# A change to a kernel

A Trainium2 kernel in raw Bass. Each change is traced through the code before it is run; then its result is given, and at the end why.

## The inputs

From the reference program:

~~~python
kernel_name = 'mk_prb_d1_jaxref_r8_70d9e1'
~~~

The reference program's inputs, by name, type and shape:

~~~text
L0_attn_hidden_states: float32 [1, 2048, 256]
L0_attn_Wq: float32 [256, 256]
L0_attn_bq: float32 [256]
L0_attn_Wk: float32 [256, 256]
L0_attn_bk: float32 [256]
L0_attn_Wv: float32 [256, 256]
L0_attn_bv: float32 [256]
L0_attn_Wo: float32 [256, 256]
L0_attn_bo: float32 [256]
L0_ffn_router_w: float32 [8, 256]
L0_ffn_gate_w: float32 [8, 176, 256]
L0_ffn_up_w: float32 [8, 176, 256]
L0_ffn_down_w: float32 [8, 256, 176]
~~~

## The kernel

This version passes the check below. Parts that the changes do not touch are left out, as marked.

~~~python
from contextlib import ExitStack
import concourse.bass as bass
from concourse import mybir
ALU = mybir.AluOpType
ACT = mybir.ActivationFunctionType
AX = mybir.AxisListType
F32 = mybir.dt.float32
BF16 = mybir.dt.bfloat16
F16 = mybir.dt.float16
I32 = mybir.dt.int32
U32 = mybir.dt.uint32
P = 128
S, HID, HEADS = 2048, 256, 16
DH = HID // HEADS
NT = S // P
HC = HID // P
START = -(-S // 10)
RECENT = S // 4
NK = START + RECENT
E, I = 8, 176
IH = I // 2
EPS = 1e-5
SCALE = DH ** -0.5
NSLOT = NT + E - 1
QB = 512
NQB = S // QB
CHUNKS = [(0, P, 0), (P, START - P, 1)] + [
    (START + P * j, P, (S - RECENT) // P + j) for j in range(RECENT // P)]
NCH = len(CHUNKS)
KR = 6 * DH
KM = KR + 2
UNITS = NCH * NQB
RING = 3
VW = 32
CW = 32
LOADS = 6 * 16
ORDER = 2 * ("MSSMSSMP" + "MSSMSSMP" + "MSSMSSP")
assert (ORDER.count("S"), ORDER.count("M"), ORDER.count("P")) == (UNITS, NT, NCH)
ROUNDS = (HEADS - 4) // RING
XR = 4
EARLY_MAX = 6 * 512
EARLY_TILES = [(0, t) for t in range(NT)] + [(1, t) for t in range(NT // 2)]
TURN_AT = 16
EARLY_AT = {8: (None, 0), 9: (None, 1)}
EARLY_AT.update({9 + n: (2 * n, 2 * n + 1) for n in range(1, 3 * NT // 4)})
assert sorted(n for pair in EARLY_AT.values() for n in pair if n is not None) == list(range(len(EARLY_TILES)))
C_ID, C_TRI, C_ONE, C_CNT = 0, P, 2 * P, 3 * P
C_REV = C_CNT + NT
C_SLOT = C_REV + E
C_END = C_SLOT + NSLOT
def layer(nc, x_d, wqk_d, wv_d, wo_d, bqk_d, bvo_d, rt_d, gu_d, dn_d, tab_d, const_d,
          q_dram, k_dram, o_dram, sum_dram, recip_dram, sorted_dram, y_dram, out_d):
    with ExitStack() as ctx:
        def sb(name, shape, dt=F32):
            return ctx.enter_context(nc.sbuf_tensor(name, shape, dt))
        def sem(name):
            return ctx.enter_context(nc.semaphore(name))
        x_sb = sb("x_sb", [P, NT, HID])
        xn = sb("xn", [P, NT, HID])
        y_tok = xn
        xnT = sb("xnT", [P, HC, S])
        attnT = xnT
        tab = sb("tab", [P, 2, S])
        wqk = sb("wqk", [P, 4, HC * HID])
        wv = sb("wv", [P, HC * HID])
        wo = sb("wo", [P, HC * HID])
        rt = sb("rt", [P, HC * VW])
        bqk = sb("bqk", [P, 2 * HC])
        bvo = sb("bvo", [P, 2 * HID])
# ... lines 70 to 73 left out
        rot = probs[:, :, :].rearrange("p r (a n) -> p r a n", a=4)
        recips = tab
        q_op = [sb(f"q_op{n}", [KM, S], BF16) for n in range(RING)]
        k_op = [sb(f"k_op{n}", [KM, NK], BF16) for n in range(RING)]
        v_all = sb("v_all", [P, HEADS * NCH * VW])
        v_op = [sb(f"v_op{n}", [P, NCH * VW]) for n in range(RING)]
        o_st = [sb(f"o_st{n}", [P, QB]) for n in range(RING)]
        sum_c = sb("sum_c", [P, RING, NT])
        recip_c = sb("recip_c", [P, RING, NT])
        parts = sb("parts", [P, 2, 3, 2, QB], BF16)
        hidT_1 = sb("hidT_1", [IH, 2 * P])
        stats = sb("stats", [P, NT, 6])
# ... lines 86 to 124 left out
        last_recip = o_st[1]
# ... lines 126 to 129 left out
        lane = v_op[2][:].bitcast(I32)[:, 0:P]
        lane16 = o_st[2][:].bitcast(F16)[:, 2 * P:3 * P]
        prob = [probs[:, 0, :], dn[:, 0:S], probs[:, 1, :], probs[:, 2, :],
                wqk[:].rearrange("p w n -> p (w n)"), gu[:, 0:S]]
        ps = ctx.enter_context(nc.psum_tensor("ps", [P, 8 * 512], F32))
        def bank(n):
            return ps[:, 512 * n:512 * n + 512]
        turned_neg = ps[0:2 * NT, 2048 - P // 2:2048].bitcast(BF16)
        early_turned_neg = ps[0:2 * NT, 4096 - P // 2:4096].bitcast(BF16)
        slot_sums = bank(1)[:, 0:NSLOT]
        ident, tri, ones = (const[:, c:c + P] for c in (C_ID, C_TRI, C_ONE))
        x_in = [sem(f"x_in{g}") for g in range(4)]
        x_first = sem("x_first")
        const_in, wqk_in, tab_in = sem("const_in"), sem("wqk_in"), sem("tab_in")
        wv_in, rt_in, expert_w_in, wo_in = (sem(n) for n in ("wv_in", "rt_in", "expert_w_in", "wo_in"))
        dve_step = sem("dve_step")
        var_ready, std_ready, xn_ready = sem("var_ready"), sem("std_ready"), sem("xn_ready")
# ... lines 147 to 158 left out
        parts_stored = [sem(f"parts_stored{n}") for n in range(2)]
        v_in_psum, v_read = sem("v_in_psum"), sem("v_read")
        ones_ready, id16_ready, iota_ready = sem("ones_ready"), sem("id16_ready"), sem("iota_ready")
        lane_ready, slot_ready, slots_summed, token_ready = (
            sem(n) for n in ("lane_ready", "slot_ready", "slots_summed", "token_ready"))
        xn_stored, residual_ready, expert_ready = sem("xn_stored"), sem("residual_ready"), sem("expert_ready")
        xs_in = [sem(f"xs_in{n}") for n in range(XR)]
        ys_stored = [sem(f"ys_stored{n}") for n in range(XR)]
        xs_turned, xsT_ready, gu_done, tanh_done, half_done, hid_done = (
            sem(n) for n in ("xs_turned", "xsT_ready", "gu_done", "tanh_done", "half_done", "hid_done"))
        hid_turned, hidT_ready, down_done, ys_ready = (
            sem(n) for n in ("hid_turned", "hidT_ready", "down_done", "ys_ready"))
        gathered = sem("gathered")
        qk_loaded, v_loaded = sem("qk_loaded"), sem("v_loaded")
        q_late = [sem(f"q_late{b}") for b in range(1, NQB)]
        max_scored, max_reduced = sem("max_scored"), sem("max_reduced")
        neg_hi, neg_ready, neg_turned, neg_copied, neg_loaded = (
            sem(n) for n in ("neg_hi", "neg_ready", "neg_turned", "neg_copied", "neg_loaded"))
        scored, exp_done, pv_done, o_copied, o_stored = (
            sem(n) for n in ("scored", "exp_done", "pv_done", "o_copied", "o_stored"))
        attn_in = [sem(f"attn_in{n}") for n in range(3)]
        last_in = [sem(f"last_in{b}") for b in range(NQB)]
        last_inverted = sem("last_inverted")
        sum_stored, sum_in, recip_done, recip_stored = (
            sem(n) for n in ("sum_stored", "sum_in", "recip_done", "recip_stored"))
        attn_ready, out_proj, y_added, out_ready, out_stored = (
            sem(n) for n in ("attn_ready", "out_proj", "y_added", "out_ready", "out_stored"))
        PROJ = [(0, 0, START, 0), (0, S - RECENT, RECENT, START)] + [
            (1, QB * b, QB, QB * b) for b in range(NQB)]
        NPROJ = len(PROJ)
        LAST = NPROJ - 1
        ROT_SLOT = (2, 1, 2, 1, 2, 1)
        def proj_bank(u, odd):
            at, n = 512 * (2 * odd if u == 0 else 6 + odd), PROJ[u][2]
            return ps[:, at:at + n]
        V_ORDER = (4, 5, 0, 1, 2, 3)
        def v_bank(c):
            at = 512 * (4, 4, 5, 5, 3, 3)[c] + HID * (c % 2)
            return ps[0:CHUNKS[c][1], at:at + HID]
        def rot_of(u, first):
            r, n = ROT_SLOT[u], PROJ[u][2]
            return rot[:, r, first:4:2, 0:n]
        block = ctx.enter_context(nc.Block())
        @block.sync
        def _(sp):
            xv = x_d.rearrange("(t p) d -> p t d", p=P)
            sp.dma_start(x_sb[:, 0:2, :], xv[:, 0:2, :]).then_inc(x_first, 16)
            for g in range(4):
                t0 = 4 * g if g else 2
                sp.dma_start(x_sb[:, t0:4 * g + 4, :], xv[:, t0:4 * g + 4, :]).then_inc(x_in[g], 16)
                if g == 1:
# ... lines 210 to 216 left out
            def store_part(u, part):
                is_q, t0, n, c0 = PROJ[u]
                sp.wait_ge((hi_ready, mid_ready, lo_ready)[part], u + 1)
                dst = (q_dram if is_q else k_dram)[part, :, c0:c0 + n].rearrange("(p two) n -> p two n", two=2)
                sp.dma_start(dst, parts[:, u % 2, part, :, 0:n]).then_inc(parts_stored[u % 2], 16)
            nv = xn_dram.rearrange("(t p) d -> p t d", p=P)
# ... lines 223 to 229 left out
            sp.dma_start(dn[80:IH, :], dn_d[80:IH, :]).then_inc(expert_w_in, 16)
            sp.dma_start(wo[:], wo_d).then_inc(wo_in, 16)
            def load_q(h, slot, part, c0=0, c1=S, done=qk_loaded):
                row, times = ((0, 3), (3, 2), (5, 1))[part]
                sp.dma_start(q_op[slot][DH * row:DH * (row + times), c0:c1],
                             q_dram[part:part + 1, bass.ds(h * DH, DH), c0:c1].rearrange("a d n -> d a n"
                                                                                     ).broadcast_to([DH, times, c1 - c0])
                             ).then_inc(done, 16)
            def load_k(h, slot, part):
                row, parts_of = ((0, 3), (3, 2), (5, 1))[part]
                sp.dma_start(k_op[slot][DH * row:DH * (row + parts_of), :],
                             k_dram[0:parts_of, bass.ds(h * DH, DH), :].rearrange("c d n -> d c n")
                             ).then_inc(qk_loaded, 16)
            def load_head(h, slot):
                for part in range(3):
                    load_q(h, slot, part)
                    load_k(h, slot, part)
            def store_ys(t):
                sp.wait_ge(ys_ready, t + 1)
                sp.dma_start(y_dram[t * P:t * P + P, :], ys[t % XR][:]).then_inc(ys_stored[t % XR], 16)
            def load_q_block(b, done):
                for part in range(3):
                    load_q(0, 0, part, QB * b, QB * b + QB, done)
            for u, part in ((0, 0), (0, 1), (0, 2), (1, 0)):
                store_part(u, part)
            STORE_AT = {2 * n: ((n, 1), (n, 2)) for n in range(1, NPROJ)}
# ... lines 256 to 280 left out
            def load_neg(h, slot):
                sp.wait_ge(neg_copied, h + 1)
                sp.dma_start(q_op[slot][KR:KM, :].rearrange("s (t p) -> s t p", p=P),
                             neg_row[:, slot, :]).then_inc(neg_loaded, 16)
            def store_o(h, slot):
                sp.wait_ge(o_copied, h + 1)
                sp.dma_start(sum_dram[bass.ds(h, 1), :].rearrange("a (b n) -> (a b) n", b=NQB),
                             o_st[slot][DH:P:VW, :]).then_inc(sum_stored, 16)
                for b in range(NQB):
                    sp.dma_start(o_dram[bass.ds(h * DH, DH), QB * b:QB * b + QB],
                                 o_st[slot][VW * b:VW * b + DH, :]).then_inc(o_stored, 16)
                sp.wait_ge(sum_stored, (h + 1) * 16)
                sp.dma_start(sum_c[:, slot, :], sum_dram[bass.ds(h, 1), :].rearrange("a (p f) -> (a p) f", p=P)
                             ).then_inc(sum_in, 16)
            def store_recip(h, slot):
                sp.wait_ge(recip_done, h + 1)
                sp.dma_start(recip_dram[bass.ds(h, 1), :].rearrange("a (p f) -> (a p) f", p=P),
                             recip_c[:, slot, :]).then_inc(recip_stored, 16)
            def head_step(h, k, first=False, load=True, turn=True):
                if load:
                    if not first:
                        sp.wait_ge(scored, h * UNITS)
                    load_head(h + 2, (k + 2) % RING)
                if not first:
                    store_o(h - 1, (k - 1) % RING)
                if turn:
                    load_neg(h + 1, (k + 1) % RING)
                if not first:
                    store_recip(h - 1, (k - 1) % RING)
            def load_attn(h0, h1, done):
                m, p0, p1 = h0 * DH // P, h0 * DH % P, (h1 - 1) * DH % P + DH
                sp.wait_ge(o_stored, 16 * NQB * h1)
                sp.dma_start(attnT[p0:p1, m, :], o_dram[h0 * DH:h1 * DH, :]).then_inc(done, 16)
                sp.wait_ge(recip_stored, 16 * h1)
                for h in range(h0, h1):
                    sp.dma_start(recips[h * DH % P:h * DH % P + DH, m, :],
                                 recip_dram[h:h + 1, :].broadcast_to([DH, S])).then_inc(done, 16)
            load_neg(0, 0)
            for t in range(NSLOT - 2, NSLOT):
                store_ys(t)
            head_step(0, 0, first=True)
            head_step(1, 1)
            with sp.Fori(0, ROUNDS) as i:
                for j in range(RING):
                    head_step(i * RING + 2 + j, (2 + j) % RING)
            load_attn(0, HEADS // 2, attn_in[0])
            head_step(14, 2, load=False)
            load_attn(HEADS // 2, HEADS - 2, attn_in[1])
            head_step(15, 0, load=False, turn=False)
            load_attn(HEADS - 2, HEADS - 1, attn_in[2])
            sp.wait_ge(o_copied, HEADS)
            for b in range(NQB):
                sp.dma_start(attnT[P - DH:P, HC - 1, QB * b:QB * b + QB],
                             o_st[0][VW * b:VW * b + DH, :]).then_inc(last_in[b], 16)
            sp.wait_ge(last_inverted, 1)
            for b in range(NQB):
                sp.dma_start(recips[P - DH:P, HC - 1, QB * b:QB * b + QB],
                             last_recip[VW * b + DH:VW * b + 2 * DH, :]).then_inc(last_in[b], 16)
            ov = out_d.rearrange("(t p) d -> p t d", p=P)
            for pair in range(NT // 2):
                sp.wait_ge(out_ready, pair + 1)
                sp.dma_start(ov[:, 2 * pair:2 * pair + 2, :], x_sb[:, 2 * pair:2 * pair + 2, :]
                             ).then_inc(out_stored, 16)
            sp.wait_ge(out_stored, 16 * (NT // 2))
        @block.gpsimd
        def _(pool):
            for n in range(RING):
                pool.memset(k_op[n][KR:KM, :], 1.0).then_inc(ones_ready, 1)
                pool.wait_ge(ones_ready, n + 1)
            pool.iota(lane, [[1, P]], base=0, channel_multiplier=0).then_inc(iota_ready, 1)
            pool.wait_ge(iota_ready, 1)
            pool.iota(token_id[:], [[P, NT]], base=0, channel_multiplier=1).then_inc(iota_ready, 1)
            pool.wait_ge(iota_ready, 2)
            pool.tensor_copy(lane16, lane).then_inc(iota_ready, 1)
            pool.wait_ge(iota_ready, 3)
            pool.memset(v_all[:], 1.0).then_inc(ones_ready, 1)
            pool.wait_ge(ones_ready, RING + 1)
            def gather(t):
                if t >= XR:
                    pool.wait_ge(xs_turned, t - XR + 1)
                pool.indirect_dma_start(
                    out=xs[t % XR], out_offset=None, in_=xn_dram,
                    in_offset=bass.IndirectOffsetOnAxis(ap=token_of[:, t:t + 1], axis=0)
                ).then_inc(xs_in[t % XR], 16)
            def copy_v(h, slot):
                pool.tensor_copy(v_op[slot][:], v_all[:, bass.ds(h * (NCH * VW), NCH * VW)]
                                 ).then_inc(v_loaded, 1)
            pool.wait_ge(xn_stored, 16 * 4)
            pool.wait_ge(token_ready, 1)
            for t in range(NSLOT):
                gather(t)
                if t == 6:
                    pool.wait_ge(v_read, NCH)
                    for h in range(RING):
                        copy_v(h, h)
            pool.wait_ge(route_ready, 1)
            for n in range(XR):
                pool.wait_ge(ys_stored[n], 16 * len(range(n, NSLOT, XR)))
            pool.wait_ge(wv_in, 32)
            def gather_result(t):
                pool.indirect_dma_start(
                    out=y_tok[:, t, :], out_offset=None, in_=y_dram,
                    in_offset=bass.IndirectOffsetOnAxis(ap=row_of[:, t:t + 1], axis=0)
                ).then_inc(gathered, 16)
                pool.tensor_tensor(x_sb[:, t, :], x_sb[:, t, :], bvo[:, HID:2 * HID], ALU.add
                                   ).then_inc(residual_ready, 1)
            for h in range(RING, HEADS):
                pool.wait_ge(pv_done, (h - 2) * NCH)
                copy_v(h, h % RING)
                for t in range(2 * (h - RING), min(2 * (h - RING) + 2, NT)):
                    gather_result(t)
        @block.tensor
        def _(pe):
            def turn_pair(pair):
                b = pair % 4
                if pair >= 4:
                    pe.wait_ge(xnT_ready, pair - 3)
                if pair % 2 == 0 or pair == NT // 2 - 1:
                    pe.wait_ge(xn_ready, pair // 2 + 1)
                else:
                    pe.wait_ge(xn_on_act, pair // 2 + 1)
                for m in range(HC):
                    for j in range(2):
# ... lines 404 to 406 left out
            def logits_part(b, m):
                return pe.matmul(bank(4)[VW * b:VW * b + VW, :], rt[:, VW * m:VW * m + VW],
                                 xnT[:, m, QB * b:QB * b + QB], start=m == 0, stop=m == HC - 1)
# ... lines 410 to 428 left out
            def project_v(c):
                rows, tile = CHUNKS[c][1:]
                for m in range(HC):
                    ins = pe.matmul(v_bank(c), xnT[:, m, P * tile:P * tile + rows],
                                    wv[:, HID * m:HID * m + HID], start=m == 0, stop=m == HC - 1)
                ins.then_inc(v_in_psum, 1)
            def project(u, odds=(0, 1)):
                is_q, t0, n, _ = PROJ[u]
                for odd in odds:
                    if u >= 2:
                        pe.wait_ge(proj_read, 2 * (u - 1) + odd + 1)
                    for m in range(HC):
                        ins = pe.matmul(proj_bank(u, odd),
                                        wqk[:, is_q, HID * m + P * odd:HID * m + P * odd + P],
                                        xnT[:, m, t0:t0 + n], start=m == 0, stop=m == HC - 1)
                    ins.then_inc(proj_ready, 1)
# ... lines 445 to 450 left out
            pe.matmul(bank(7)[:, NT * E:2 * NT * E], ones, upto[:], start=True, stop=True,
                      skip_group_check=True).then_inc(rank_ready, 1)
            pe.wait_ge(wv_in, 32)
            for c in V_ORDER[:2]:
# ... lines 455 to 466 left out
            def turn_rows(t):
                slot = t % XR
                pe.wait_ge(xs_in[slot], (t // XR + 1) * 16)
                if t > 0:
                    pe.wait_ge(xsT_ready, t)
                for m in range(HC):
                    ins = pe.transpose(bank(2)[:, P * m:P * m + P], xs[slot][:, P * m:P * m + P], ident)
                ins.then_inc(xs_turned, 1)
            expert_of = {}
            def load_expert(t):
                expert_of[t] = pe.value_load(expert[0:1, bass.ds(t, 1)], min_val=0, max_val=E - 1)
            def gate_up(t, b, free=True):
                e = expert_of[t]
                pe.wait_ge(xsT_ready, t + 1)
                if free:
                    pe.wait_ge(hid_done, t - 1)
                for m in range(HC):
                    ins = pe.matmul(bank(b)[:, 0:2 * I], xsT[b][:, P * m:P * m + P],
                                    gu[:, bass.ds(e * (HC * 2 * I) + 2 * I * m, 2 * I)],
                                    start=m == 0, stop=m == HC - 1)
                ins.then_inc(gu_done, 1)
            def down(t, b, free=True):
                e = expert_of.pop(t)
                pe.wait_ge(hidT_ready, t + 1)
                if free:
                    pe.wait_ge(ys_ready, t - 1)
                else:
                    pe.wait_ge(v_read, 4 + 2 * t)
                for m in range(2):
                    ins = pe.matmul(bank(4 + b)[:, 0:HID], hidT[b][:, P * m:P * m + P],
                                    dn[:, bass.ds(e * (2 * HID) + HID * m, HID)],
                                    start=m == 0, stop=m == 1)
                ins.then_inc(down_done, 1)
            def turn_hidden(t, b):
                pe.wait_ge(hid_done, t + 1)
                if t > 0:
                    pe.wait_ge(hidT_ready, t)
                else:
                    pe.wait_ge(v_read, 2)
                for m in range(2):
                    ins = pe.transpose(bank(3)[0:IH, P * m:P * m + P], hid[b][:, IH * m:IH * m + IH], ident)
                ins.then_inc(hid_turned, 1)
            def early_max_tile(n):
                h, t = EARLY_TILES[n]
                if n:
                    pe.wait_ge(max_reduced, n)
                if n == NT:
                    pe.wait_ge(qk_loaded, 2 * LOADS)
                    pe.wait_ge(neg_copied, 1)
                if h == 0 and t in (4, 8, 12):
                    pe.wait_ge(q_late[t // 4 - 1], 3 * 16)
# ... lines 518 to 521 left out
            def max_tile(h, t, slot):
                pe.wait_ge(max_reduced, h * NT + t - 1)
                at = 1024 * (t % 2)
                if t == 3:
                    pe.wait_ge(neg_copied, h)
                if t == 1:
                    turn_neg(h - 1, (slot - 1) % RING)
                for c0, n in ((0, 512), (512, NK - 512)):
                    for r in range(0, P, CW):
                        ins = pe.matmul(ps[r:r + CW, at + c0:at + c0 + n],
                                        q_op[slot][0:KR, P * t + r:P * t + r + CW],
                                        k_op[slot][0:KR, c0:c0 + n], start=True, stop=True)
                ins.then_inc(max_scored, 1)
            def turn_neg(h, slot, into=turned_neg):
                pe.wait_ge(neg_ready, h + 1)
                pe.transpose(into, neg[:, slot, :], id16[:]).then_inc(neg_turned, 1)
# ... lines 538 to 561 left out
            PROJECT_IN = {0: (2, 1), 1: (3, 0), 2: (3, 1), 3: (4, 0), 4: (4, 1), 5: (LAST, 0), 6: (LAST, 1)}
            pe.wait_ge(proj_read, 2)
            pe.wait_ge(expert_ready, 1)
            load_expert(0)
            turn_rows(0)
            project(2, (0,))
            pe.wait_ge(expert_w_in, 48)
            for s in range(NSLOT + 2):
                expert_step(s)
            def pv(h, c, slot, head0=False):
                rows = CHUNKS[c][1]
                pe.wait_ge(exp_done, h * UNITS + NQB * (c + 1))
                if c == 0:
                    pe.wait_ge(v_loaded, h + 1)
                    if not head0:
                        pe.wait_ge(o_copied, h)
                for b in range(NQB):
                    ins = pe.matmul(bank(7)[VW * b:VW * b + VW, :], v_op[slot][0:rows, VW * c:VW * c + VW],
                                    prob[c][0:rows, QB * b:QB * b + QB],
                                    start=c == 0, stop=c == NCH - 1)
                ins.then_inc(pv_done, 1)
            def head_step(h, k, first=False, rest_of_next=True, start_after=True):
                u = j = p = 0
                for what in ORDER:
                    if what == "S":
                        c, b = divmod(u, NQB)
                        c0, rows, _ = CHUNKS[c]
                        if not (first and u < RING):
                            pe.wait_ge(exp_done, h * UNITS + u - (RING - 1))
                        if u == 0:
                            pe.wait_ge(neg_loaded, (h + 1) * 16)
                        for r in range(0, rows, CW):
                            w = min(CW, rows - r)
                            ins = pe.matmul(bank(4 + u % RING)[r:r + w, :], k_op[k][:, c0 + r:c0 + r + w],
                                            q_op[k][:, QB * b:QB * b + QB], start=True, stop=True)
                        ins.then_inc(scored, 1)
                        u += 1
                    elif what == "M":
                        if j < NT // 2 and rest_of_next:
                            max_tile(h + 1, NT // 2 + j, (k + 1) % RING)
                        if j >= NT // 2 and start_after:
                            if j == NT // 2:
                                pe.wait_ge(qk_loaded, (h + 3) * LOADS)
                            max_tile(h + 2, j - NT // 2, (k + 2) % RING)
                        if j == NT // 2 + 1 and rest_of_next and not start_after:
                            pe.wait_ge(max_reduced, (h + 2) * NT)
                            turn_neg(h + 1, (k + 1) % RING)
                        j += 1
                    else:
                        if p > 0:
                            pv(h, p - 1, k, first)
                        elif not first:
                            pv(h - 1, NCH - 1, (k - 1) % RING)
                        p += 1
            pe.wait_ge(ones_ready, RING + 1)
            pe.wait_ge(hidT_ready, NSLOT)
            pe.wait_ge(ys_ready, NSLOT)
            head_step(0, 0, first=True)
            head_step(1, 1)
            for h in range(2, HEADS - 2):
                head_step(h, h % RING)
            head_step(14, 2, start_after=False)
            head_step(15, 0, rest_of_next=False, start_after=False)
            pv(15, NCH - 1, 0)
            def out_tile(t, m):
                pe.wait_ge(attn_ready, NQB * m + t // 4 + 1)
                ins = pe.matmul(ps[:, HID * t:HID * t + HID], attnT[:, m, P * t:P * t + P],
                                wo[:, HID * m:HID * m + HID], start=m == 0 and t % 2 == 0,
                                stop=m == HC - 1, skip_group_check=True)
                if m == HC - 1 and t % 2 == 1:
                    ins.then_inc(out_proj, 1)
            pe.wait_ge(wo_in, 16)
            pe.wait_ge(neg_copied, HEADS)
            for m in range(HC):
                for t in range(NT):
                    if m == 0 and t == NT // 2:
                        pe.wait_ge(exp_done, HEADS * UNITS)
                        pe.wait_ge(o_copied, HEADS)
                    out_tile(t, m)
        @block.vector
        def _(dve):
            steps = [0]
            def step(ins):
                steps[0] += 1
                ins.then_inc(dve_step, 1)
            def settle():
                dve.wait_ge(dve_step, steps[0])
            def moments(g):
                for t in range(4 * g, 4 * g + 4):
                    if t == 0:
                        dve.wait_ge(x_first, 16)
                    elif t == 2 or t % 4 == 0:
                        dve.wait_ge(x_in[g], 16)
                    step(dve.bn_stats(stats[:, t, :], x_sb[:, t, :]))
                settle()
                for t in range(4 * g, 4 * g + 4):
                    step(dve.bn_aggr(mv[:, t, :], stats[:, t, :]))
                settle()
                dve.tensor_scalar(var[:, 4 * g:4 * g + 4], mv[:, 4 * g:4 * g + 4, 1], EPS, None,
                                  ALU.add).then_inc(var_ready, 1)
            def normalize(g):
                dve.wait_ge(std_ready, g + 1)
                step(dve.reciprocal(rstd[:, 4 * g:4 * g + 4], std[:, 4 * g:4 * g + 4]))
                settle()
                dve.scalar_tensor_tensor(shift[:, 4 * g:4 * g + 4], mv[:, 4 * g:4 * g + 4, 0], -1.0,
                                         rstd[:, 4 * g:4 * g + 4], ALU.mult, ALU.mult).then_inc(scale_ready, 1)
                for t in range(4 * g, 4 * g + (2 if g < 3 else 4)):
                    ins = dve.tensor_scalar(xn[:, t, :], x_sb[:, t, :], mv[:, t, 0:1], rstd[:, t:t + 1],
                                            ALU.subtract, ALU.mult)
                ins.then_inc(xn_ready, 1)
            step(dve.memset(tiles_upto[:], 0.0))
# ... lines 673 to 684 left out
            dve.wait_ge(xT_in_psum, NT // 2)
            dve.tensor_copy(xnT[:, :, S - 2 * P:S], bank(3).rearrange("p (m n) -> p m n", m=HC)
                            ).then_inc(last_xnT_ready, 1)
            def over_tokens(ap):
                return ap.rearrange("p (a e) -> p a e", a=1).broadcast_to([P, NT, E])
            def over_experts(ap):
                return ap.rearrange("p (t a) -> p t a", a=1).broadcast_to([P, NT, E])
# ... lines 692 to 707 left out
            dve.wait_ge(hot_ready, 1)
            dve.tensor_tensor_scan(upto[:], later[:], hot[:], 0.0, ALU.mult, ALU.add).then_inc(upto_ready, 1)
            step(dve.tensor_scalar(te["gone"][:], by_token[0], -3.0e38, None, ALU.mult))
            settle()
# ... lines 712 to 739 left out
                def over_slots(ap):
                    return ap.rearrange("p (t a) -> p t a", a=1).broadcast_to([P, NT, NSLOT])
# ... lines 742 to 753 left out
            def second_best():
                step(dve.tensor_reduce(tk["second"][:], te["rest"][:], AX.X, ALU.max))
                settle()
                dve.tensor_tensor(tk["gap"][:], tk["second"][:], tk["top"][:], ALU.subtract
                                  ).then_inc(gap_ready, 1)
            def copy_token_of():
                dve.wait_ge(slots_summed, 1)
                dve.tensor_copy(token_of[:], slot_sums).then_inc(token_ready, 1)
            def experts():
                ends = tiles_upto[:, 1:E].rearrange("p (a e) -> p a e", a=1)
                step(dve.tensor_tensor(
                    past[:], ends.broadcast_to([P, NSLOT, E - 1]),
                    const[:, C_SLOT:C_SLOT + NSLOT].rearrange("p (s a) -> p s a", a=1
                                                              ).broadcast_to([P, NSLOT, E - 1]), ALU.is_le))
                settle()
                step(dve.tensor_reduce(expert_f[:], past[:], AX.X, ALU.add))
                settle()
                dve.tensor_copy(expert[:], expert_f[:]).then_inc(expert_ready, 1)
            def weights():
                dve.wait_ge(ratio_ready, 1)
                step(dve.tensor_scalar(tk["denom"][:], tk["ratio"][:], 1.0, None, ALU.add))
                settle()
                step(dve.reciprocal(tk["weight"][:], tk["denom"][:]))
            def over_odds(u, fn):
                t0, n = PROJ[u][1:3]
                return tab[:, fn:fn + 1, t0:t0 + n].broadcast_to([P, 2, n])
            def times_cos(u):
                dve.wait_ge(proj_read, 2 * (u + 1))
                dve.tensor_tensor(rot_of(u, 0), rot_of(u, 1), over_odds(u, 0), ALU.mult).then_inc(cos_ready, 1)
            def times_sin(u):
                dve.wait_ge(cos_ready, u + 1)
                dve.tensor_tensor(rot_of(u, 1), rot_of(u, 1), over_odds(u, 1), ALU.mult).then_inc(sin_ready, 1)
            def turn(u):
                n, r = PROJ[u][2], ROT_SLOT[u]
                dve.wait_ge(sin_ready, u + 1)
                dve.tensor_tensor(rot[:, r, 0, 0:n], rot[:, r, 0, 0:n], rot[:, r, 3, 0:n], ALU.subtract
                                  ).then_inc(turned_ready, 1)
                dve.tensor_tensor(rot[:, r, 2, 0:n], rot[:, r, 2, 0:n], rot[:, r, 1, 0:n], ALU.add
                                  ).then_inc(turned_ready, 1)
            def rest(u):
                n = PROJ[u][2]
                dve.wait_ge(turned_ready, 2 * (u + 1))
                dve.wait_ge(hi_ready, u + 1)
                dve.tensor_tensor(rot_of(u, 1), rot_of(u, 0), parts[:, u % 2, 0, :, 0:n],
                                  ALU.subtract).then_inc(rest_ready, 1)
            def lowest(u):
                n = PROJ[u][2]
                dve.wait_ge(mid_ready, u + 1)
                dve.tensor_tensor(parts[:, u % 2, 2, :, 0:n], rot_of(u, 1), parts[:, u % 2, 1, :, 0:n],
                                  ALU.subtract).then_inc(lo_ready, 1)
            v_view = v_all[:].rearrange("p (h c w) -> p h c w", h=HEADS, c=NCH)
            def add_bv(n):
                c = V_ORDER[n]
                rows = CHUNKS[c][1]
                dve.wait_ge(v_in_psum, n // 2 * 2 + 2)
                dve.tensor_tensor(v_view[0:rows, :, c, 0:DH], v_bank(c).rearrange("p (h d) -> p h d", h=HEADS),
                                  bvo[0:rows, 0:HID].rearrange("p (h d) -> p h d", h=HEADS),
                                  ALU.add).then_inc(v_read, 1)
# ... lines 812 to 829 left out
            def early_reduce_tile(n):
                h, t = EARLY_TILES[n]
                dve.wait_ge(max_scored, n + 1)
                dve.tensor_reduce(mx[:, h, t:t + 1], ps[:, EARLY_MAX:EARLY_MAX + NK], AX.X, ALU.max
                                  ).then_inc(max_reduced, 1)
            def reduce_tile(h, t, slot):
                dve.wait_ge(max_scored, h * NT + t + 1)
                at = 1024 * (t % 2)
                dve.tensor_reduce(mx[:, slot, t:t + 1], ps[:, at:at + NK], AX.X, ALU.max
                                  ).then_inc(max_reduced, 1)
            def negate(h, slot):
                dve.wait_ge(max_reduced, (h + 1) * NT)
                dve.tensor_scalar(neg[:, slot, 0:NT], mx[:, slot, :], -1.0, None, ALU.mult
                                  ).then_inc(neg_hi, 1)
                dve.wait_ge(neg_hi, h + 1)
                dve.scalar_tensor_tensor(neg[:, slot, NT:2 * NT], mx[:, slot, :], -1.0,
                                         neg[:, slot, 0:NT], ALU.mult, ALU.subtract
                                         ).then_inc(neg_ready, 1)
            def copy_neg(h, slot, early=False, early0=False):
                dve.wait_ge(neg_turned, h + 1)
                if not early:
                    dve.wait_ge(neg_loaded, (h - 2) * 16)
                dve.tensor_copy(neg_row[:, slot, :], early_turned_neg if early0 else turned_neg
                                ).then_inc(neg_copied, 1)
            def expert_step(s):
                b = s % 2
# ... lines 856 to 888 left out
            def invert(h, slot):
                dve.wait_ge(sum_in, (h + 1) * 16)
                if not (isinstance(h, int) and h == 0):
                    dve.wait_ge(recip_stored, h * 16)
                dve.reciprocal(recip_c[:, slot, :], sum_c[:, slot, :]).then_inc(recip_done, 1)
            def head_step(h, k, rest_of_next=True, start_after=True, early=False):
                if rest_of_next:
                    for t in range(NT // 2, NT):
                        reduce_tile(h + 1, t, (k + 1) % RING)
                    negate(h + 1, (k + 1) % RING)
                if start_after:
                    for t in range(2):
                        reduce_tile(h + 2, t, (k + 2) % RING)
                if rest_of_next:
                    copy_neg(h + 1, (k + 1) % RING, early)
                if start_after:
                    for t in range(2, NT // 2):
                        reduce_tile(h + 2, t, (k + 2) % RING)
                if not (isinstance(h, int) and h == 0):
                    invert(h - 1, (k - 1) % RING)
            head_step(0, 0, early=True)
            head_step(1, 1, early=True)
            with dve.Fori(0, ROUNDS) as i:
                for j in range(RING):
                    head_step(i * RING + 2 + j, (2 + j) % RING)
            head_step(14, 2, start_after=False)
            def divide(m, p0, p1, b, done=None):
                rows = slice(p0, p1)
                cols = slice(QB * b, QB * b + QB)
                ins = dve.tensor_tensor(attnT[rows, m, cols], attnT[rows, m, cols], recips[rows, m, cols],
                                        ALU.mult)
                if done is not None:
                    ins.then_inc(done, 1)
            dve.wait_ge(attn_in[0], 16 * (1 + HEADS // 2))
            for b in range(NQB):
                divide(0, 0, P, b, attn_ready)
            dve.wait_ge(residual_ready, NT)
            dve.wait_ge(gathered, 16 * NT)
            for t in range(NT):
                dve.scalar_tensor_tensor(x_sb[:, t, :], y_tok[:, t, :], tk["weight"][:, t:t + 1],
                                         x_sb[:, t, :], ALU.mult, ALU.add).then_inc(y_added, 1)
            invert(14, 2)
            dve.wait_ge(attn_in[1], 16 * (1 + HEADS // 2 - 2))
            for b in range(NQB):
                divide(1, 0, P - 2 * DH, b)
            dve.wait_ge(o_copied, HEADS)
            dve.wait_ge(o_stored, 16 * NQB * (HEADS - 2))
            dve.reciprocal(last_recip[:], o_st[0][:]).then_inc(last_inverted, 1)
            dve.wait_ge(attn_in[2], 32)
            for b in range(NQB):
                dve.wait_ge(last_in[b], 32)
                divide(1, P - 2 * DH, P, b, attn_ready)
            dve.wait_ge(y_added, NT)
            for pair in range(NT // 2):
                dve.wait_ge(out_proj, pair + 1)
                both = x_sb[:, 2 * pair:2 * pair + 2, :].rearrange("p t d -> p (t d)")
                dve.tensor_tensor(both, bank(pair), both, ALU.add).then_inc(out_ready, 1)
        @block.scalar
        def _(act):
            def root(g):
                act.wait_ge(var_ready, g + 1)
                act.activation(std[:, 4 * g:4 * g + 4], var[:, 4 * g:4 * g + 4], ACT.Sqrt
                               ).then_inc(std_ready, 1)
            def copy_xT(pair):
                act.wait_ge(xT_in_psum, pair + 1)
                act.copy(xnT[:, :, 2 * P * pair:2 * P * pair + 2 * P],
                         bank(pair % 4).rearrange("p (m n) -> p m n", m=HC)).then_inc(xnT_ready, 1)
            def normalize(g):
                act.wait_ge(scale_ready, g + 1)
                for t in range(4 * g + 2, 4 * g + 4):
                    ins = act.activation(xn[:, t, :], x_sb[:, t, :], ACT.Identity, bias=shift[:, t:t + 1],
                                         scale=rstd[:, t:t + 1])
                ins.then_inc(xn_on_act, 1)
            root(0)
            for g in range(1, 4):
                root(g)
# ... lines 965 to 968 left out
            act.wait_ge(logits_T_ready, 1)
            act.copy(logits_T[:], bank(4)).then_inc(logits_T_copied, 1)
            act.wait_ge(wqk_in, 32)
            def biased(u, odd):
                is_q, _, n, _ = PROJ[u]
                col = HC * is_q + odd
                act.wait_ge(proj_ready, 2 * u + odd + 1)
                if u >= 2:
                    act.wait_ge(lo_ready, u - 1)
                act.activation(rot[:, ROT_SLOT[u], 1 + 2 * odd, 0:n], proj_bank(u, odd), ACT.Identity,
                               bias=bqk[:, col:col + 1], scale=1.0).then_inc(proj_read, 1)
            def highest(u):
                n = PROJ[u][2]
                act.wait_ge(turned_ready, 2 * (u + 1))
                if u >= 2:
                    act.wait_ge(parts_stored[u % 2], 48 * (u // 2))
                act.copy(parts[:, u % 2, 0, :, 0:n], rot_of(u, 0)).then_inc(hi_ready, 1)
            def middle(u):
                n = PROJ[u][2]
                act.wait_ge(rest_ready, u + 1)
                act.copy(parts[:, u % 2, 1, :, 0:n], rot_of(u, 1)).then_inc(mid_ready, 1)
            def copy_rows(t):
                b = t % 2
                act.wait_ge(xs_turned, t + 1)
                if t >= 2:
                    act.wait_ge(gu_done, t - 1)
                act.copy(xsT[b], bank(2)[:, 0:HC * P]).then_inc(xsT_ready, 1)
            def copy_hidden(t):
                act.wait_ge(hid_turned, t + 1)
                if t >= 2:
                    act.wait_ge(down_done, t - 1)
                act.copy(hidT[t % 2], bank(3)[0:IH, 0:2 * P]).then_inc(hidT_ready, 1)
            BIASED_AT = {2 * n: n + 2 for n in range(LAST - 1)}
            HIGH_AT = {2 * n + 1: n + 1 for n in range(LAST)}
            MID_AT = {2 * n: n for n in range(NPROJ)}
            def expert_step(s):
                b = s % 2
                if s < NSLOT:
                    act.wait_ge(gu_done, s + 1)
                    if s >= 2:
                        act.wait_ge(half_done, s - 1)
                    act.activation(th[b], bank(b)[:, 0:I], ACT.Tanh, scale=0.5).then_inc(tanh_done, 1)
                if s + 1 < NSLOT:
                    copy_rows(s + 1)
                if s in MID_AT:
                    middle(MID_AT[s])
                if s >= 2:
                    slot = (s - 2) % XR
                    act.wait_ge(down_done, s - 1)
                    if s - 2 >= XR:
                        act.wait_ge(ys_stored[slot], (s - 2) // XR * 16)
                    act.copy(ys[slot][:], bank(4 + b)[:, 0:HID]).then_inc(ys_ready, 1)
                if 1 <= s <= NSLOT:
                    copy_hidden(s - 1)
# ... lines 1023 to 1034 left out
            for s in range(NSLOT + 2):
                expert_step(s)
            def copy_o(h, slot):
                act.wait_ge(pv_done, (h + 1) * NCH)
                if not (isinstance(h, int) and h == 0):
                    act.wait_ge(o_stored, h * (16 * NQB))
                act.copy(o_st[slot][:], bank(7)).then_inc(o_copied, 1)
            def head_step(h, k, first=False):
                for u in range(UNITS):
                    c, b = divmod(u, NQB)
                    rows = CHUNKS[c][1]
                    if b == 0 and not first:
                        act.wait_ge(pv_done, h * NCH + (c + 1 - NCH))
                    act.wait_ge(scored, h * UNITS + u + 1)
                    act.activation(prob[c][0:rows, QB * b:QB * b + QB], bank(4 + u % RING)[0:rows, :],
                                   ACT.Exp, scale=SCALE).then_inc(exp_done, 1)
                    if u == NQB and not first:
                        copy_o(h - 1, (k - 1) % RING)
            head_step(0, 0, first=True)
            head_step(1, 1)
            with act.Fori(0, ROUNDS) as i:
                for j in range(RING):
                    head_step(i * RING + 2 + j, (2 + j) % RING)
            for h in (14, 15):
                head_step(h, h % RING)
            copy_o(HEADS - 1, 0)
def _tables():
    import numpy as np
    f = np.float32
    theta = f(1.0) / np.power(f(10000.0), np.arange(0, DH, 2, dtype=f) / f(DH))
    angle = np.arange(S, dtype=f)[:, None] * theta[None, :]
    sin, cos = np.sin(angle).T, np.cos(angle).T
    tab = np.stack([np.tile(cos, (P // (DH // 2), 1)), np.tile(sin, (P // (DH // 2), 1))], axis=1)
    const = np.zeros((P, C_END), f)
    const[:, C_ID:C_ID + P] = np.eye(P)
    const[:, C_TRI:C_TRI + P] = np.triu(np.ones((P, P)), 1)
    const[:, C_ONE:C_ONE + P] = 1.0
    const[:, C_CNT:C_CNT + NT] = P * np.arange(NT)
    const[:, C_REV:C_REV + E] = E - np.arange(E)
    const[:, C_SLOT:C_SLOT + NSLOT] = np.arange(NSLOT)
    return np.ascontiguousarray(tab.reshape(P, 2 * S), f), const
def kernel(L0_attn_hidden_states, L0_attn_Wq, L0_attn_bq, L0_attn_Wk, L0_attn_bk, L0_attn_Wv, L0_attn_bv,
           L0_attn_Wo, L0_attn_bo, L0_ffn_router_w, L0_ffn_gate_w, L0_ffn_up_w, L0_ffn_down_w):
    import numpy as np
    import concourse.bacc as bacc
    from concourse.bass_utils import run_bass_kernel_spmd
    split = np.arange(HID).reshape(-1, 2).T.reshape(-1)
    def turned(w):
        w = np.asarray(w)
        return w.T.reshape(HC, P, -1).transpose(1, 0, 2).reshape(P, -1)
    def column(b):
        return np.asarray(b).reshape(HC, P).T
    wk, wq, bk, bq = (np.asarray(a) for a in (L0_attn_Wk, L0_attn_Wq, L0_attn_bk, L0_attn_bq))
    gate_up = np.concatenate([np.asarray(L0_ffn_gate_w), np.asarray(L0_ffn_up_w)], axis=1)
# ... lines 1089 to 1091 left out
    arrays = {
        "x": np.asarray(L0_attn_hidden_states).reshape(S, HID),
        "wqk": np.concatenate([turned(wk[split]), turned(wq[split])], axis=1),
        "wv": turned(L0_attn_Wv),
        "wo": turned(L0_attn_Wo),
        "bqk": np.concatenate([column(bk[split]), column(bq[split])], axis=1),
        "bvo": np.concatenate([np.asarray(L0_attn_bv), np.asarray(L0_attn_bo)]).reshape(1, 2 * HID),
        "rt": np.pad(turned(L0_ffn_router_w).reshape(P, HC, E), ((0, 0), (0, 0), (0, VW - E))).reshape(P, -1),
        "gu": gate_up,
        "dn": down.reshape(IH, -1),
# ... lines 1102 to 1106 left out
    ins = [nc.dram_tensor(n, a.shape, F32, kind="ExternalInput").ap() for n, a in arrays.items()]
    scratch = [nc.dram_tensor(n, shape, dt, kind="Internal").ap() for n, shape, dt in (
        ("q_parts", (3, HID, S), BF16), ("k_parts", (3, HID, NK), BF16),
        ("attn_out", (HID, S), F32), ("softmax_sums", (HEADS, S), F32),
        ("softmax_recips", (HEADS, S), F32), ("sorted_rows", (NSLOT * P, HID), F32),
        ("sorted_results", (NSLOT * P, HID), F32))]
    out = nc.dram_tensor("out", (S, HID), F32, kind="ExternalOutput").ap()
# ... lines 1114 to 1117 left out
~~~

## The check

Each version is built for the chip and then run in the instruction-level simulator with its race detector on. The run must end, and the outputs must be finite and agree with the reference within bounds. A version can fail by a data race, a semaphore race, a deadlock, NaN or inf, wrong values, a read of memory that it has not written, or a refusal by the build. The simulator fills memory that was never written with NaN and refuses most reads of bytes that still belong to an earlier tile. The race detector takes semaphore waits and drains, with what follows from them, as order. Queue order serves between TensorE's matmuls and transposes, except in the row-tile case below; on another engine it does not order a compute instruction's write after an earlier compute instruction's read, whatever the distance. It also counts as data races, when nothing orders them, two engines on one PSUM bank and 32-partition quadrant, reads included; two matmuls from different row tiles of one tiling mode into one bank and quadrant; and two Pool instructions in which different Q7 cores both read or both write the same 16 partitions, the cores being counted from each operand's start partition. A wait on an engine's compute instruction covers its earlier compute instructions. Most reads of SBUF or PSUM bytes last written under another tensor's name are refused, padding included.

## Change 1, to the kernel above

~~~diff
--- before.py
+++ after.py
@@ -37,6 +37,9 @@
 ORDER = 2 * ("MSSMSSMP" + "MSSMSSMP" + "MSSMSSP")
 assert (ORDER.count("S"), ORDER.count("M"), ORDER.count("P")) == (UNITS, NT, NCH)
 ROUNDS = (HEADS - 4) // RING
+EARLY_OUT = 4 * 2
+OUT_SLOTS = {6 + n: n for n in range(EARLY_OUT)}
+PAIRS = [2 * b + half for half in range(2) for b in range(NQB)]
 XR = 4
 EARLY_MAX = 6 * 512
 EARLY_TILES = [(0, t) for t in range(NT)] + [(1, t) for t in range(NT // 2)]
@@ -177,7 +180,8 @@
         scored, exp_done, pv_done, o_copied, o_stored = (
             sem(n) for n in ("scored", "exp_done", "pv_done", "o_copied", "o_stored"))
         attn_in = [sem(f"attn_in{n}") for n in range(3)]
-        last_in = [sem(f"last_in{b}") for b in range(NQB)]
+        last_copied, last_o_in = sem("last_copied"), sem("last_o_in")
+        last_recip_in = [sem(f"last_recip_in{n}") for n in range(2)]
         last_inverted = sem("last_inverted")
         sum_stored, sum_in, recip_done, recip_stored = (
             sem(n) for n in ("sum_stored", "sum_in", "recip_done", "recip_stored"))
@@ -328,17 +332,20 @@
             load_attn(HEADS // 2, HEADS - 2, attn_in[1])
             head_step(15, 0, load=False, turn=False)
             load_attn(HEADS - 2, HEADS - 1, attn_in[2])
-            sp.wait_ge(o_copied, HEADS)
+            sp.wait_ge(last_copied, 2)
             for b in range(NQB):
                 sp.dma_start(attnT[P - DH:P, HC - 1, QB * b:QB * b + QB],
-                             o_st[0][VW * b:VW * b + DH, :]).then_inc(last_in[b], 16)
-            sp.wait_ge(last_inverted, 1)
-            for b in range(NQB):
-                sp.dma_start(recips[P - DH:P, HC - 1, QB * b:QB * b + QB],
-                             last_recip[VW * b + DH:VW * b + 2 * DH, :]).then_inc(last_in[b], 16)
+                             o_st[0][VW * b:VW * b + DH, :]).then_inc(last_o_in, 16)
+            for half in range(2):
+                sp.wait_ge(last_inverted, half + 1)
+                c0 = QB // 2 * half
+                for b in range(NQB):
+                    sp.dma_start(recips[P - DH:P, HC - 1, QB * b + c0:QB * b + c0 + QB // 2],
+                                 last_recip[VW * b + DH:VW * b + 2 * DH, c0:c0 + QB // 2]
+                                 ).then_inc(last_recip_in[half], 16)
             ov = out_d.rearrange("(t p) d -> p t d", p=P)
-            for pair in range(NT // 2):
-                sp.wait_ge(out_ready, pair + 1)
+            for n, pair in enumerate(PAIRS):
+                sp.wait_ge(out_ready, n + 1)
                 sp.dma_start(ov[:, 2 * pair:2 * pair + 2, :], x_sb[:, 2 * pair:2 * pair + 2, :]
                              ).then_inc(out_stored, 16)
             sp.wait_ge(out_stored, 16 * (NT // 2))
@@ -580,6 +587,11 @@
                                     prob[c][0:rows, QB * b:QB * b + QB],
                                     start=c == 0, stop=c == NCH - 1)
                 ins.then_inc(pv_done, 1)
+            def out_tile(t, m):
+                pe.wait_ge(attn_ready, NQB if m else t // 4 + 1)
+                return pe.matmul(ps[:, HID * t:HID * t + HID], attnT[:, m, P * t:P * t + P],
+                                 wo[:, HID * m:HID * m + HID], start=m == 0 and t % 2 == 0,
+                                 stop=m == HC - 1, skip_group_check=True)
             def head_step(h, k, first=False, rest_of_next=True, start_after=True):
                 u = j = p = 0
                 for what in ORDER:
@@ -603,6 +615,12 @@
                             if j == NT // 2:
                                 pe.wait_ge(qk_loaded, (h + 3) * LOADS)
                             max_tile(h + 2, j - NT // 2, (k + 2) % RING)
+                        if h == HEADS - 1 and j in OUT_SLOTS:
+                            if OUT_SLOTS[j] == 0:
+                                pe.wait_ge(wo_in, 16)
+                                pe.wait_ge(neg_copied, HEADS)
+                                pe.wait_ge(max_reduced, HEADS * NT)
+                            out_tile(OUT_SLOTS[j], 0)
                         if j == NT // 2 + 1 and rest_of_next and not start_after:
                             pe.wait_ge(max_reduced, (h + 2) * NT)
                             turn_neg(h + 1, (k + 1) % RING)
@@ -623,21 +641,16 @@
             head_step(14, 2, start_after=False)
             head_step(15, 0, rest_of_next=False, start_after=False)
             pv(15, NCH - 1, 0)
-            def out_tile(t, m):
-                pe.wait_ge(attn_ready, NQB * m + t // 4 + 1)
-                ins = pe.matmul(ps[:, HID * t:HID * t + HID], attnT[:, m, P * t:P * t + P],
-                                wo[:, HID * m:HID * m + HID], start=m == 0 and t % 2 == 0,
-                                stop=m == HC - 1, skip_group_check=True)
-                if m == HC - 1 and t % 2 == 1:
-                    ins.then_inc(out_proj, 1)
-            pe.wait_ge(wo_in, 16)
-            pe.wait_ge(neg_copied, HEADS)
-            for m in range(HC):
-                for t in range(NT):
-                    if m == 0 and t == NT // 2:
-                        pe.wait_ge(exp_done, HEADS * UNITS)
-                        pe.wait_ge(o_copied, HEADS)
-                    out_tile(t, m)
+            pe.wait_ge(exp_done, HEADS * UNITS)
+            for t in range(EARLY_OUT, NT):
+                if t == NT - 2:
+                    pe.wait_ge(last_copied, 2)
+                out_tile(t, 0)
+            for n, pair in enumerate(PAIRS):
+                pe.wait_ge(attn_ready, NQB + n + 1)
+                for t in (2 * pair, 2 * pair + 1):
+                    ins = out_tile(t, 1)
+                ins.then_inc(out_proj, 1)
         @block.vector
         def _(dve):
             steps = [0]
@@ -931,16 +944,22 @@
             dve.wait_ge(attn_in[1], 16 * (1 + HEADS // 2 - 2))
             for b in range(NQB):
                 divide(1, 0, P - 2 * DH, b)
-            dve.wait_ge(o_copied, HEADS)
             dve.wait_ge(o_stored, 16 * NQB * (HEADS - 2))
-            dve.reciprocal(last_recip[:], o_st[0][:]).then_inc(last_inverted, 1)
+            for half in range(2):
+                dve.wait_ge(last_copied, half + 1)
+                cols = slice(QB // 2 * half, QB // 2 * half + QB // 2)
+                dve.reciprocal(last_recip[:, cols], o_st[0][:, cols]).then_inc(last_inverted, 1)
             dve.wait_ge(attn_in[2], 32)
-            for b in range(NQB):
-                dve.wait_ge(last_in[b], 32)
-                divide(1, P - 2 * DH, P, b, attn_ready)
+            dve.wait_ge(last_o_in, 16 * NQB)
+            rows = slice(P - 2 * DH, P)
+            for n, pair in enumerate(PAIRS):
+                dve.wait_ge(last_recip_in[n // NQB], 16 * NQB)
+                cols = slice(2 * P * pair, 2 * P * pair + 2 * P)
+                dve.tensor_tensor(attnT[rows, 1, cols], attnT[rows, 1, cols], recips[rows, 1, cols], ALU.mult
+                                  ).then_inc(attn_ready, 1)
             dve.wait_ge(y_added, NT)
-            for pair in range(NT // 2):
-                dve.wait_ge(out_proj, pair + 1)
+            for n, pair in enumerate(PAIRS):
+                dve.wait_ge(out_proj, n + 1)
                 both = x_sb[:, 2 * pair:2 * pair + 2, :].rearrange("p t d -> p (t d)")
                 dve.tensor_tensor(both, bank(pair), both, ALU.add).then_inc(out_ready, 1)
         @block.scalar
@@ -1057,7 +1076,11 @@
                     head_step(i * RING + 2 + j, (2 + j) % RING)
             for h in (14, 15):
                 head_step(h, h % RING)
-            copy_o(HEADS - 1, 0)
+            act.wait_ge(pv_done, HEADS * NCH)
+            act.wait_ge(o_stored, (HEADS - 1) * (16 * NQB))
+            for half in range(2):
+                cols = slice(QB // 2 * half, QB // 2 * half + QB // 2)
+                act.copy(o_st[0][:, cols], bank(7)[:, cols]).then_inc(last_copied, 1)
 def _tables():
     import numpy as np
     f = np.float32
~~~

### Trace

1. Hunks in diff order.
- Constants: `EARLY_OUT` = 8, `OUT_SLOTS` = {6:0 … 13:7}, `PAIRS` = [0,2,4,6,1,3,5,7].
- Semaphores: `last_in[0..3]` replaced by `last_copied`, `last_o_in`, `last_recip_in[0..1]`; the count stays four.
- SP tail: `attnT` loads wait `last_copied` 2; `recips` loads split by half; stores follow `PAIRS`.
- PE: `out_tile` defined earlier, waits `attn_ready` `NQB if m else t // 4 + 1`.
- PE `head_step`: for h = 15, tiles 0..7, m = 0, into banks 0..3 at M slots 6..13.
- PE tail: tiles 8..15, m = 0 (banks 4..7), then m = 1 in `PAIRS` order.
- DVE tail: reciprocal of `o_st[0]` into `last_recip` (= `o_st[1]`) in halves; divide and add by pair.
- ACT tail: `copy_o(15, 0)` replaced by two half copies of bank 7 that increment `last_copied`.

2. Removed waits. `o_copied` now ends at 15. Printed waits on it: `store_o(h - 1)` up to h−1 = 14 needs 15; `pv(h, 0)` with h = 15 needs 15. All three `wait_ge(o_copied, HEADS)` lines (SP, PE, DVE) are removed by the diff. Nothing printed asks for 16.

3. Do early tiles overwrite live PSUM? Tile t covers columns 256t..256t+256, so t = 0..7 spans banks 0..3. `max_tile` uses columns 0..717 and 1024..1741 (NK = 205 + 512 = 717), banks 0..3, read by `reduce_tile`; `pe.wait_ge(max_reduced, HEADS * NT)` = 256 covers the last read. `turned_neg` sits in columns 1984..2048 of bank 3, read by `copy_neg`; `neg_copied` ≥ 16 covers head 15's copy, done in DVE `head_step(14, 2)`. Head 15 has both flags false, so no `max_tile` or `turn_neg` follows. Scores use banks 4..6, `pv` bank 7. Banks 0..3 are free.

4. Can the early waits block? At j = 6, PE needs `attn_ready` ≥ 1, from `divide(0, 0, P, b, attn_ready)` after `attn_in[0]` ≥ 144. SP issues `load_attn(0, 8)` after the loop, needing only `o_stored` ≥ 512 and `recip_stored` ≥ 128, both long passed. DVE `head_step(14, 2)` ends with `invert(13)`, fed by `store_o(13)` in SP `head_step(14)`, which needs `o_copied` 14, produced at u = 4 of ACT's head 14. All of this precedes PE head 15. Tiles 4..7 need `attn_ready` ≥ 2, same DVE loop. The early waits resolve.

5. Accumulation bits. Even t has `start=True` and clears the bank's bits; odd t finds its columns clear and overwrites; m = 1 adds. The Trainium skill, "PSUM — Partial Sum Buffer", names this idiom and states that a start clears only the bank holding its output. Between m = 0 and m = 1 on banks 0..3, the other matmuls start in banks 4..7 only. For banks 4..7, t = 8, 10, 12, 14 start after all scores and `pv(15, 5)`. `pv` rows of 77 use the full row tile from partition 0. Sums are intact.

6. PE tail against ACT readers. Banks 4..6: `pe.wait_ge(exp_done, HEADS * UNITS)` = 384 precedes t = 8. Bank 7 (t = 14, 15): `wait_ge(last_copied, 2)` at t = 14 covers both half copies. While ACT reads bank 7, PE writes banks 4..6 only. ACT's copies follow `pv_done` ≥ 96, the last write to bank 7.

7. ACT writes to `o_st[0]`. The earlier reader is `store_o(12)`: four `o_dram` DMAs and the sum DMA. `o_stored` ≥ 15·64 = 960 is the same value `copy_o(15)` used and is the final total. The sum DMA of head 12 completed before `sp.wait_ge(sum_stored, 208)`, which precedes the later stores counted in 960. The two copies write disjoint columns 0..256 and 256..512; back-to-back reads of one bank by one engine are no collision.

8. DVE reciprocals. Half 0 reads `o_st[0][:, 0:256]` after `last_copied` ≥ 1 while ACT writes 256..512: disjoint SBUF bytes. The write goes to `o_st[1]`, last read by `store_o(13)`. The wait `o_stored` ≥ 896 was formerly preceded by `o_copied` ≥ 16, which implied `o_stored` ≥ 960 through ACT. Does the bare wait at 896 now become ambiguous? Head 14's stores increment from 896 to 960 and are issued after `o_copied` ≥ 15; `copy_o(14)` waited `o_stored` ≥ 14·64 = 896 first. So head 14's increments are ordered after 896 was reached by heads 0..13 alone. Also DVE has already passed `attn_in[1]`, issued after SP's own wait at 896, and `invert(14)`. The wait is unambiguous, and `last_copied` ≥ 1 restores the 960 ordering before the write.

9. New DMA semaphores. `last_o_in`: four DMAs, one wait at 64, the full total. `last_recip_in[half]`: four DMAs each, wait at 64. The Trainium skill, "DMA: Bandwidth & Descriptors", warns about partial counts on a shared semaphore; only totals are awaited here. `last_copied` and `last_inverted` each have one engine incrementing in program order, waited at 1 and 2.

10. Index match. Half `half`, block b fills `recips` columns 512b + 256·half .. +256 from `last_recip` rows 32b+16..32b+32, columns c0..c0+256; both sides are [16, 256]. Pair = 2b + half covers columns 256·pair, the same range. n = 0: pair 0, half 0; n = 3: pair 6 (1536..1792), half 0; n = 4: pair 1 (256..512), `n // NQB` = 1; n = 7: pair 7, half 1. Rows 96..128 hold head 14 (`attn_in[2]` ≥ 32) and head 15 (`last_o_in`). Both inputs start at partition 96. Every pair reads loaded bytes.

11. m = 1 matmuls. `attn_ready` runs 4 → 12; PE waits 5 + n before pair n, whose tiles t = 2·pair, 2·pair+1 read columns 256·pair..+256. The inner wait at `NQB` is already met. Rows 0..96 come from `divide(1, 0, P - 2 * DH, b)` without an increment, earlier on DVE, and a wait on a later DVE instruction covers them. Later divides touch other columns.

12. Final add and store. `out_proj` n+1 marks pair `PAIRS[n]`; DVE reads `bank(pair)`, while PE goes on to a different bank, each pair owning one. All m = 0 writes precede on PE. SP stores `x_sb` of `PAIRS[n]` after `out_ready` n+1, and `out_stored` totals 128. DVE finishes all divides before the first add, and none depends on PE's tail, so no cycle: `last_copied` ← `pv_done` 96, `o_stored` 960 ← `store_o(14)`, issued before SP waits on `last_copied`.

13. Overwrite of `attnT`/`recips` aliases (`xnT`, `tab`) at rows 112..128: issued after `last_copied`, which follows `pv_done` 96, as late as before. Left-out lines (in early_max_tile, expert_step, route) are not printed; PE's `hidT_ready` and `ys_ready` waits before head 0 are unchanged.

14. Weighing. No fault was found. The riskiest new access is `out_tile(6, 0)`/`out_tile(7, 0)` writing bank 3 during head 15, closed by the waits on `neg_copied` 16 and `max_reduced` 256; next is bank 7, closed by `pe.wait_ge(last_copied, 2)`. The version is expected to pass.

Verdict before the run: it passes the check (chance of passing: 88 in 100).

### Result

The version passed the check.

## Why change 1 passed

A near version failed with a data race:

~~~text
PsumBankConflict: PSUM bank conflict (core 0): DVE READ(ps) and the earlier Activation READ(ps) both use PSUM bank 7, partitions 0-31, and nothing orders them: the earlier instruction is Activation instruction #535 and engine DVE is only synchronized with Activation instructions through #534.
Prior Instruction I-8496 : ACT TensorCopy wait:S[o_stored]>=960 out=[dt.float32@o_st0_set:[[512, 128], [1, 512]]] in=[dt.float32@ps_set+3584:[[4096, 128], [1, 512]]]  update:S[o_copied]++1
Current Instruction I-7495 : DVE Reciprocal wait:S[o_stored]>=896 out=[dt.float32@o_st1_set:[[512, 128], [1, 256]]] in=[dt.float32@ps_set+3584:[[4096, 128], [1, 256]]]  update:S[last_inverted]++1
~~~

From that version to this one:

~~~diff
--- before.py
+++ after.py
@@ -181,5 +181,5 @@
             sem(n) for n in ("scored", "exp_done", "pv_done", "o_copied", "o_stored"))
         attn_in = [sem(f"attn_in{n}") for n in range(3)]
-        last_o_in = sem("last_o_in")
+        last_copied, last_o_in = sem("last_copied"), sem("last_o_in")
         last_recip_in = [sem(f"last_recip_in{n}") for n in range(2)]
         last_inverted = sem("last_inverted")
@@ -333,5 +333,5 @@
             head_step(15, 0, load=False, turn=False)
             load_attn(HEADS - 2, HEADS - 1, attn_in[2])
-            sp.wait_ge(o_copied, HEADS)
+            sp.wait_ge(last_copied, 2)
             for b in range(NQB):
                 sp.dma_start(attnT[P - DH:P, HC - 1, QB * b:QB * b + QB],
@@ -645,6 +645,5 @@
             for t in range(EARLY_OUT, NT):
                 if t == NT - 2:
-                    pe.wait_ge(o_copied, HEADS)
-                    pe.wait_ge(last_inverted, 2)
+                    pe.wait_ge(last_copied, 2)
                 out_tile(t, 0)
             for n, pair in enumerate(PAIRS):
@@ -946,9 +945,9 @@
             for b in range(NQB):
                 divide(1, 0, P - 2 * DH, b)
-            dve.wait_ge(pv_done, HEADS * NCH)
             dve.wait_ge(o_stored, 16 * NQB * (HEADS - 2))
             for half in range(2):
+                dve.wait_ge(last_copied, half + 1)
                 cols = slice(QB // 2 * half, QB // 2 * half + QB // 2)
-                dve.reciprocal(last_recip[:, cols], bank(7)[:, cols]).then_inc(last_inverted, 1)
+                dve.reciprocal(last_recip[:, cols], o_st[0][:, cols]).then_inc(last_inverted, 1)
             dve.wait_ge(attn_in[2], 32)
             dve.wait_ge(last_o_in, 16 * NQB)
@@ -1078,5 +1077,9 @@
             for h in (14, 15):
                 head_step(h, h % RING)
-            copy_o(HEADS - 1, 0)
+            act.wait_ge(pv_done, HEADS * NCH)
+            act.wait_ge(o_stored, (HEADS - 1) * (16 * NQB))
+            for half in range(2):
+                cols = slice(QB // 2 * half, QB // 2 * half + QB // 2)
+                act.copy(o_st[0][:, cols], bank(7)[:, cols]).then_inc(last_copied, 1)
 def _tables():
     import numpy as np
~~~

The tightest place is bank 7 in the tail. It holds head 15's output and sums, and tiles 14 and 15 of the projection then overwrite it. Here ScalarE reads it first, in two half copies after `pv_done` reaches 96. VectorE takes its reciprocal from SBUF, `dve.reciprocal(last_recip[:, cols], o_st[0][:, cols])`, behind `dve.wait_ge(last_copied, half + 1)`. TensorE writes the bank only after `pe.wait_ge(last_copied, 2)`.

The near version inverted straight from `bank(7)[:, cols]`, after waiting on `pv_done` and `o_stored`. Neither wait orders it against the ScalarE copy in `copy_o(HEADS - 1, 0)`. The message names that pair: I-8496 (ACT copy into `o_st0`) and I-7495 (DVE Reciprocal), both reading bank 7, partitions 0-31. The deciding rule is that two engines may not use one bank and quadrant unordered, reads included. The Trainium skill, "PSUM — Partial Sum Buffer", states this and reports a collision error and wrong data for a ScalarE read against a VectorE read on trn2; message and page agree. The original kernel also read `o_st[0]`, there behind `o_copied`. Neither version was run on a chip.

The trace in hindsight. The forecast was right. Steps 6 and 8 decided it: bank 7 is read by ScalarE alone until `last_copied` 2, and the reciprocal reads `o_st[0]` behind `last_copied`.

Step 4 says `load_attn(0, 8)` needs counts "both long passed", which is correct, and in step 5 "the other matmuls start in banks 4..7 only" holds. Its remark on "`pv` rows of 77" concerns matmuls that the change leaves as they were. Step 13 rested on left-out lines; the result settles that doubt too. The `o_stored` 896 question of step 8 is closed as traced.

To carry over. When a tail is shortened so that VectorE can start on a result earlier, list every engine that reads the PSUM bank: a second engine that reads the same bank and quadrant has to be ordered after the first, as by a wait on it, or can read the SBUF copy behind that copy's semaphore.
